# A change to a kernel

A Trainium2 kernel in raw Bass. Each change is traced through the code before it is run; then its result is given, and at the end why.

## The inputs

The reference program's inputs, by name, type and shape:

~~~text
L0_attn_x: float32 [4, 2048, 256]
L0_attn_in_proj_w: float32 [1024, 256]
L0_attn_conv_w: float32 [512, 1, 4]
L0_attn_conv_b: float32 [512]
L0_attn_x_proj_w: float32 [96, 512]
L0_attn_dt_proj_w: float32 [512, 64]
L0_attn_dt_proj_b: float32 [512]
L0_attn_A_log: float32 [512, 16]
L0_attn_out_proj_w: float32 [256, 512]
L0_ffn_Wg_DN: float32 [256, 8]
L0_ffn_Wl1_ND2H: float32 [8, 256, 1024]
L0_ffn_Wl2_NHD: float32 [8, 512, 256]
L0_c: float32 [4, 256]
L0_wmod: float32 [256, 1536]
~~~

## The kernel

This version passes the check below. Parts that the changes do not touch are left out, as marked.

~~~python
from contextlib import ExitStack
import concourse.bass as bass
from concourse import mybir
F32 = mybir.dt.float32
I32 = mybir.dt.int32
ALU = mybir.AluOpType
ACT = mybir.ActivationFunctionType
AX_X = mybir.AxisListType.X
P = 128
BATCH, SEQ, D = 4, 2048, 256
DI, DT_RANK, STATE, KCONV = 512, 64, 16, 4
NEXP, H = 8, 512
NR = NEXP - 1
T = 512
NCHUNK = BATCH * SEQ // T
CPB = SEQ // T
TT = T // P
KD = D // P
KI = DI // P
DS = 32
NSET = DI // DS
NF = P // DS
NG = STATE // NF
SPC = P // DS
RING = 8
ABANK = 3
NBANK = 2
EPS = 1e-5
BIG = 3.4028234e38
NTILE = BATCH * SEQ // P
SLOT_TILES = NTILE + NR - 1
DT_ROWS = DT_RANK + 1
PROJ = DT_ROWS + 2 * STATE
SHARED_SETS = (6, 7, 10, 11, 14, 15)
OWN_SETS = tuple(s for s in range(NSET) if s not in SHARED_SETS)
EMPTY = 1 << 20
def hold(eng, sem, value, held):
    eng.wait_ge(sem, value)
    eng.sem_inc(held, 1)
def setup_program(nc, ins, t, mod2_dram, gb_dram, wout_dram):
    with ExitStack() as ctx:
        sem = lambda n: ctx.enter_context(nc.semaphore(n))
        sb = lambda n, s: ctx.enter_context(nc.sbuf_tensor(n, s, F32))
# ... lines 44 to 47 left out
        pc = ctx.enter_context(nc.psum_tensor("pc", [P, 2 * KD, BATCH], F32))
        pr = ctx.enter_context(nc.psum_tensor("pr", [P, 2, 2, D], F32))
# ... lines 50 to 92 left out
        def _(act):
            act.wait_ge(c_loaded, 2 * 16)
            nc.scalar.activation(cs[:], cT[:], ACT.Silu).then_inc(c_silu, 1)
            act.wait_ge(a_loaded, 16)
            nc.scalar.activation(t["a"][:], t["a"][:], ACT.Exp).then_inc(a_exp, 1)
# ... lines 98 to 101 left out
                for kc in range(KD):
                    last = nc.vector.tensor_copy(csb[:, b, kc, :], cs[:, kc, b:b + 1].to_broadcast([P, P]))
            last.then_inc(c_spread, 1)
            dve.wait_ge(a_exp, 1)
            nc.vector.tensor_scalar(t["a"][:], t["a"][:], -1.0, None, ALU.mult)
            dve.wait_ge(selectors, 2 + NF)
            nc.vector.tensor_copy(t["spread"][:], t["gather"][:].unsqueeze(1).to_broadcast([P, NF, DS]))
            dve.wait_ge(w_loaded, 6 * 16)
            for j in range(KI):
                for k in range(KCONV):
                    nc.vector.tensor_scalar(t["w_conv"][:, j, k, :], t["ident"][:], t["cw"][:, j, k:k + 1], None, ALU.mult)
            dve.wait_ge(cols_ready, 1)
            nc.vector.tensor_copy(t["sa"][:], pc[:, 0:KD, :])
            nc.vector.tensor_scalar(t["ca"][:], pc[:, KD:2 * KD, :], 1.0, None, ALU.add).then_inc(cols_kept, 1)
            step = 0
            for b in range(BATCH):
                dve.wait_ge(row_ready, b + 1)
                nc.vector.tensor_copy(rows[:, 0:2, :], pr[:, 0, :, :]).then_inc(rows_step, 1)
                nc.vector.tensor_copy(mod2[:, 1, b, :], pr[:, 1, 0, :])
                nc.vector.tensor_scalar(mod2[:, 0, b, :], pr[:, 1, 1, :], 1.0, None, ALU.add).then_inc(row_kept, 1)
                dve.wait_ge(rows_step, step + 1)
                nc.vector.tensor_scalar(pos[:], rows[:, 0:2, :], 0.0, None, ALU.is_ge)
                nc.vector.tensor_scalar(rows[:, 2:4, :], rows[:, 0:2, :], -1.0, None, ALU.mult).then_inc(rows_step, 1)
                dve.wait_ge(rows_step, step + 2)
                nc.vector.tensor_tensor(rows[:, 2:4, :], rows[:, 2:4, :], rows[:, 0:2, :], ALU.max)
                nc.vector.tensor_scalar(pos[:], pos[:], 2.0, -1.0, ALU.mult, ALU.add).then_inc(rows_step, 1)
                dve.wait_ge(rows_step, step + 3)
                nc.vector.tensor_scalar(rows[:, 2:4, :], rows[:, 2:4, :], 0.25, None, ALU.max).then_inc(rows_step, 1)
                dve.wait_ge(rows_step, step + 4)
                nc.vector.tensor_tensor(ga[:, b, :], rows[:, 2, :], pos[:, 0, :], ALU.mult)
                nc.vector.tensor_tensor(mod2[:, 2, b, :], rows[:, 3, :], pos[:, 1, :], ALU.mult).then_inc(rows_step, 1)
                step += 5
                dve.wait_ge(rows_step, step)
                nc.vector.tensor_tensor(w_ga[:, b], w_raw[:], ga[:, b:b + 1, :].to_broadcast([P, KI, D]), ALU.mult).then_inc(scaled, 1)
        @block.tensor
        def _(pe):
            pe.wait_ge(c_loaded, 2 * 16)
            pe.wait_ge(c_silu, 1)
            for n in range(2 * KD):
                for kc in range(KD):
                    last = nc.tensor.matmul(pc[:, n, :], wmod[:, kc, n * P:(n + 1) * P], cs[:, kc, :],
                                            start=(kc == 0), stop=(kc == KD - 1))
            last.then_inc(cols_ready, 1)
            pe.wait_ge(c_spread, 1)
            for b in range(BATCH):
                if b:
                    pe.wait_ge(row_kept, b)
                for n, part in enumerate((2, 5, 3, 4)):
                    for kc in range(KD):
                        last = nc.tensor.matmul(pr[:, n // 2, n % 2, :], csb[:, b, kc, :], wmod[:, kc, part * D:(part + 1) * D],
                                                start=(kc == 0), stop=(kc == KD - 1))
                last.then_inc(row_ready, 1)
def mamba_program(nc, ins, t, bc_dram, x1_dram, wout_dram):
    x_in = ins["x"].rearrange("(c t p) d -> c p t d", t=TT, p=P)
    x1_out = x1_dram.rearrange("(c t p) d -> c p t d", t=TT, p=P)
    with ExitStack() as ctx:
        sem = lambda n: ctx.enter_context(nc.semaphore(n))
        sb = lambda n, s: ctx.enter_context(nc.sbuf_tensor(n, s, F32))
        ps = lambda n, s: ctx.enter_context(nc.psum_tensor(n, s, F32))
        xin = sb("xin", [P, TT, D])
        hT = xin[:].rearrange("p t d -> p (t d)").rearrange("p (k t) -> p k t", k=KD)
        stats, mv = sb("stats", [P, TT, 6]), sb("mv", [P, TT, 2])
        var, mean, rstd, shift = (sb(n, [P, TT]) for n in ("var", "mean", "rstd", "shift"))
        xpad, us, res = t["xpad"], sb("us", [P, 2, KI, T]), sb("res", [P, 2, KI, T])
        xdbl = sb("xdbl", [PROJ, T])
        delta, xres = sb("delta", [P, KI, T]), sb("xres", [P, TT, D])
        d_rep, u_rep = sb("d_rep", [P, 2, KI, T]), sb("u_rep", [P, 2, 2, T])
        b_rep, c_rep = sb("b_rep", [P, 2, NG * T]), sb("c_rep", [P, 2, NG * T])
        hs = sb("hs", [P, RING, NG, T])
        state = t["state"]
        banks = [ps(f"bank{i}", [P, T]) for i in range(NBANK)]
        y_ps, u_ps, dA = ps("y_ps", [P, T]), ps("u_ps", [P, 2, T]), ps("dA", [P, ABANK, T])
        x_loaded, stats_ready, rstd_step, shift_ready, xn_ready = sem("x_loaded"), sem("stats_ready"), sem("rstd_step"), sem("shift_ready"), sem("xn_ready")
        ln_step, hT_ready = sem("ln_step"), sem("hT_ready")
        turned, xs_made, res_made, conv_made = sem("turned"), sem("xs_made"), sem("res_made"), sem("conv_made")
        xdbl_made, dt_made, db_made, out_made = sem("xdbl_made"), sem("dt_made"), sem("db_made"), sem("out_made")
        halo_ready = sem("halo_ready")
        xs_ready, us_pre, us_ready, res_pre, res_ready = sem("xs_ready"), sem("us_pre"), sem("us_ready"), sem("res_pre"), sem("res_ready")
        xdbl_ready, bc_kept, bc_loaded = sem("xdbl_ready"), sem("bc_kept"), sem("bc_loaded")
        abs_ready, exp_ready, log_ready, delta_ready, du_ready = sem("abs_ready"), sem("exp_ready"), sem("log_ready"), sem("delta_ready"), sem("du_ready")
        drep_loaded, urep_loaded = [sem("drep_loaded0"), sem("drep_loaded1")], [sem("urep_loaded0"), sem("urep_loaded1")]
        da_ready, u_made = sem("da_ready"), sem("u_made")
        dbu_own, dbu_shared, scan_done, state_saved, hc_ready = sem("dbu_own"), sem("dbu_shared"), sem("scan_done"), sem("state_saved"), sem("hc_ready")
        y_ready, yg_ready = sem("y_ready"), sem("yg_ready")
        held, wout_loaded = sem("held"), sem("wout_loaded")
        xres_loaded, x1_ready, x1_stored = sem("xres_loaded"), sem("x1_ready"), sem("x1_stored")
        block = ctx.enter_context(nc.Block())
        N_OWN, N_SHARED = len(OWN_SETS), len(SHARED_SETS)
        plan = {0: [("T", 0), ("T", 1), ("XS", 0)], 1: [("XS", 1), ("XS", 2)], 2: [("XS", 3)], 3: [("CV", 0), ("CV", 1)],
                4: [("OP", 0), ("CV", 2)], 5: [("CV", 3), ("OP", 1)], 7: [("RS", 0), ("RS", 1)], 8: [("XP", 0), ("RS", 2)],
                9: [("RS", 3), ("DT", 0), ("DT", 1)], 10: [("DT", 2), ("DT", 3)], 12: [("DB", 0), ("DB", 1)], 13: [("DB", 2), ("DB", 3)]}
        order = [g for s in range(NSET) for g in plan.get(s, [])]
        front, back = [g for g in order if g[0] != "OP"], [g for g in order if g[0] == "OP"]
        bank_of = {g: i % NBANK for i, g in enumerate(order)}
        SUM_AT, SILU_AT, SILU_RES_AT, EXP_AT, LOG_AT, STATS_AT, RSTD_AT, DU_AT, NORM_AT = 2, 6, 9, 10, 11, 11, 10, 12, 15
        SHARED_AT = {1: (6, 7), 5: (10, 11), 9: (14, 15)}
        made = {"T": turned, "XS": xs_made, "RS": res_made, "CV": conv_made, "XP": xdbl_made, "DT": dt_made, "DB": db_made, "OP": out_made}
        kept = {"T": hT_ready, "XS": xs_ready, "RS": res_pre, "CV": us_pre, "XP": xdbl_ready, "DT": abs_ready, "DB": delta_ready, "OP": x1_ready}
        many = {"T": KD, "XS": KI, "RS": KI, "CV": KI, "XP": 1, "DT": KI, "DB": KI, "OP": 2}
        known = lambda c: isinstance(c, int)
        def count(g, c):
            chunk = 0 if c is None else c + 1 if g in front else c - 1
            return many[g[0]] * chunk + g[1] + 1
        def take_bank(pe, g, c):
            same = lambda x: bank_of[x] == bank_of[g]
            is_there = lambda x, b: x in front if known(b) and b == 0 else x in back if known(b) and b >= NCHUNK - 1 else True
            if c is None:
                before = [(x, None) for x in front[:front.index(g)] if same(x)]
            else:
                ahead = back[:back.index(g)] if known(c) and c == NCHUNK else order[:order.index(g)]
                before = [(x, c) for x in ahead if same(x) and is_there(x, c)]
                if not before:
                    earlier = c - 1 if not (known(c) and c == 0) else None
                    seq = front if earlier is None else order
                    before = [(x, earlier) for x in seq if same(x) and (earlier is None or is_there(x, earlier))]
            if before:
                x, b = before[-1]
                pe.wait_ge(kept[x[0]], count(x, b))
            return banks[bank_of[g]]
        def read_bank(eng, g, c):
            eng.wait_ge(made[g[0]], count(g, c))
            return banks[bank_of[g]]
        def bodies(eng, body):
            body(0, 0)
            body(1, 1)
            with eng.Fori(2, NCHUNK - 1 - CPB, CPB) as c:
                for i in range(CPB):
                    body(c + i if i else c, (2 + i) % CPB)
            body(NCHUNK - 2, 2)
            body(NCHUNK - 1, 3)
        has_back = lambda c: not (known(c) and c == 0)
        has_front = lambda c: not (known(c) and c == NCHUNK - 1)
        has_ahead = lambda c: not (known(c) and c >= NCHUNK - 2)
        @block.sync
        def _(sp):
            def load_x(f):
                sp.dma_start(xin[:], x_in[f]).then_inc(x_loaded, 16)
            def load_w_out(b):
                sp.dma_start(t["w_out"][:], wout_dram[b]).then_inc(wout_loaded, 16)
            def spread_bc(f, par):
                sp.wait_ge(xdbl_ready, f + 1)
                sp.dma_start(bc_dram, xdbl[DT_ROWS:PROJ, :]).then_inc(bc_kept, 16)
                hold(sp, bc_kept, 16 * f + 16, held)
                if not known(f) or f >= 2:
                    sp.wait_ge(dbu_own, N_OWN * (f - 1))
                    sp.wait_ge(dbu_shared, N_SHARED * (f - 1))
                    sp.wait_ge(hc_ready, NSET * (f - 1))
                for n, rep in enumerate((b_rep, c_rep)):
                    for nf in range(NF):
                        r = n * STATE + nf * NG
                        sp.dma_start(rep[DS * nf:DS * nf + DS, par, :],
                                     bc_dram[r:r + NG, :].rearrange("n t -> (n t)").partition_broadcast(DS)).then_inc(bc_loaded, 16)
            def spread_delta(c, q):
                hold(sp, delta_ready, KI * (c + 1), held)
                if not (known(c) and c == 0 and q < 2):
                    hold(sp, da_ready, NG * (NSET * c + KI * (q - 1)), held)
                for nf in range(NF):
                    sp.dma_start(d_rep[DS * nf:DS * nf + DS, q % 2], delta[DS * q:DS * q + DS, :, :]).then_inc(drep_loaded[q % 2], 16)
            def spread_u(c, q, par):
                hold(sp, du_ready, c + 1, held)
                if q == 3:
                    hold(sp, dbu_shared, N_SHARED * c + 2, held)
                elif not (known(c) and c == 0):
                    hold(sp, dbu_shared, N_SHARED * c - (2 if q == 2 else 0), held)
                for nf in range(NF):
                    sp.dma_start(u_rep[DS * nf:DS * nf + DS, q % 2], us[DS * q:DS * q + DS, par, 2:4, :]).then_inc(urep_loaded[q % 2], 16)
            def body(c, m):
                par = m % 2
                spread_delta(c, 1)
                spread_u(c, 1, par)
                if has_back(c):
                    if not (known(c) and c == 1):
                        hold(sp, x1_stored, 16 * (c - 1), held)
                    sp.dma_start(xres[:], x_in[c - 1]).then_inc(xres_loaded, 16)
                spread_u(c, 2, par)
                spread_delta(c, 2)
                if has_back(c):
                    if m == 0:
                        hold(sp, out_made, 2 * c, held)
                        load_w_out(c // CPB)
                    hold(sp, x1_ready, 2 * c, held)
                    sp.dma_start(x1_out[c - 1], xres[:]).then_inc(x1_stored, 16)
                spread_u(c, 3, par)
                spread_delta(c, 3)
                if has_ahead(c):
                    hold(sp, res_made, KI * (c + 2), held)
                    load_x(c + 2)
                if has_front(c):
                    spread_bc(c + 1, 1 - par)
                    spread_delta(c + 1, 0)
# ... lines 292 to 304 left out
        def _(pe):
            def group(g, c, f, par=0):
                kind, j = g
                ps_ = take_bank(pe, g, c)
                if kind == "T":
                    if j == 0:
                        pe.wait_ge(xn_ready, f + 1)
                    for tt in range(TT):
                        last = nc.tensor.transpose(ps_[:, tt * P:(tt + 1) * P], xin[:, tt, j * P:(j + 1) * P], t["ident"][:])
                elif kind in ("XS", "RS"):
                    col = j * P + (DI if kind == "RS" else 0)
                    pe.wait_ge(hT_ready, KD * f + KD)
                    for k in range(KD):
                        last = nc.tensor.matmul(ps_[:, :], t["w_in"][:, k, col:col + P], hT[:, k, :], start=(k == 0), stop=(k == KD - 1))
                elif kind == "CV":
                    pe.wait_ge(xs_ready, KI * f + j + 1)
                    for k in range(KCONV):
                        last = nc.tensor.matmul(ps_[:, :], t["w_conv"][:, j, k, :], xpad[:, j, k:k + T], start=(k == 0), stop=(k == KCONV - 1))
                elif kind == "XP":
                    pe.wait_ge(us_ready, f + 1)
                    for k in range(KI):
                        last = nc.tensor.matmul(ps_[0:PROJ, :], t["w_x"][:, k, :], us[:, 1 - par, k, :], start=(k == 0), stop=(k == KI - 1))
                elif kind in ("DT", "DB"):
                    pe.wait_ge(xdbl_ready, f + 1)
                    last = nc.tensor.matmul(ps_[:, :], t["w_dt"][:, j * P:(j + 1) * P], xdbl[0:DT_ROWS, :], start=True, stop=True)
                elif kind == "OP":
                    pe.wait_ge(yg_ready, KI * c)
                    if j == 0:
                        pe.wait_ge(wout_loaded, 16 * ((c - 1) // CPB) + 16)
                    for h in range(2):
                        for k in range(KI):
                            tt = 2 * j + h
                            last = nc.tensor.matmul(ps_[:, h * D:(h + 1) * D], res[:, 1 - par, k, tt * P:(tt + 1) * P], t["w_out"][:, k, :],
                                                    start=(k == 0), stop=(k == KI - 1))
                last.then_inc(made[kind], 1)
# ... lines 340 to 344 left out
                if not (known(c) and c == 0 and i < 2):
                    pe.wait_ge(dbu_own, N_OWN * c + i - 1)
                nc.tensor.matmul(u_ps[:, i % 2, :], t["spread"][DS * q:DS * q + DS].rearrange("p f d -> p (f d)"), us[DS * q:DS * q + DS, par, j, :],
                                 start=True, stop=True, tile_position=(DS * q, 0)).then_inc(u_made, 1)
            def sum_states(c, j):
                pe.wait_ge(hc_ready, NSET * c + SPC * (j + 1))
                if not (known(c) and c == 0 and j == 0):
                    pe.wait_ge(yg_ready, KI * c + j)
                for g in range(NG):
                    for q in range(SPC):
                        last = nc.tensor.matmul(y_ps[DS * q:DS * q + DS, :], t["gather"][:], hs[:, (SPC * j + q) % RING, g, :],
                                                start=(g == 0), stop=(g == NG - 1), skip_group_check=True,
                                                tile_position=(0, DS * q))
                last.then_inc(y_ready, 1)
            def body(c, m):
                par = m % 2
                for s in range(NSET):
                    if s + 2 in OWN_SETS:
                        spread_u(c, s + 2, par)
                    for g in plan.get(s, []):
                        if has_front(c) if g in front else has_back(c):
                            group(g, c, c + 1, par)
                    if s == SUM_AT and has_back(c):
                        sum_states(c - 1, KI - 1)
                    if s > SPC and s % SPC == SUM_AT:
                        sum_states(c, s // SPC - 1)
                    if s + 2 >= NSET and has_front(c):
                        spread_u(c + 1, s + 2 - NSET, 1 - par)
            for g in front:
                group(g, None, 0, 1)
            spread_u(0, 0, 0)
            spread_u(0, 1, 0)
            bodies(pe, body)
            sum_states(NCHUNK - 1, KI - 1)
            for g in back:
                group(g, NCHUNK, None, 0)
        @block.scalar
        def _(act):
            def halo(f, m):
                act.wait_ge(conv_made, KI * f)
                nc.scalar.activation(xpad[:, :, 0:KCONV - 1], t["none"][:] if m == 0 else xpad[:, :, T:T + KCONV - 1], ACT.Copy).then_inc(halo_ready, 1)
                act.wait_ge(halo_ready, f)
            def group(g, c, f, m, first=False):
                kind, j = g
                if kind in ("OP", "DB"):
                    return
                half, b = m % 2, f // CPB
                second = known(f) and f == 1
                if kind == "XS" and j == 0 and not first:
                    halo(f, m)
                ps_ = read_bank(act, g, c)
                if kind == "T":
                    if j == 0:
                        act.wait_ge(turned, KD * (f + 1))
                    nc.scalar.activation(hT[:, j, :], ps_[:, :], ACT.Identity, scale=t["ca"][:, j, bass.ds(b, 1)],
                                         bias=t["sa"][:, j, bass.ds(b, 1)]).then_inc(hT_ready, 1)
                elif kind == "XS":
                    nc.scalar.activation(xpad[:, j, KCONV - 1:], ps_[:, :], ACT.Copy).then_inc(xs_ready, 1)
                elif kind == "RS":
                    if j == 0 and not first and not second:
                        act.wait_ge(out_made, 2 * (f - 1))
                    nc.scalar.activation(res[:, half, j, :], ps_[:, :], ACT.Copy).then_inc(res_pre, 1)
                elif kind == "CV":
                    if j == 0 and not first and not second:
                        act.wait_ge(u_made, N_OWN * (f - 1))
                        act.wait_ge(urep_loaded[0], 16 * NF * (f - 1))
                        act.wait_ge(urep_loaded[1], 16 * NF * 2 * (f - 1))
                    nc.scalar.activation(us[:, half, j, :], ps_[:, :], ACT.Identity, bias=t["cb"][:, j:j + 1]).then_inc(us_pre, 1)
                elif kind == "XP":
                    if not first:
                        act.wait_ge(db_made, KI * f)
                        act.wait_ge(bc_kept, 16 * f)
                    nc.scalar.activation(xdbl[:, :], ps_[0:PROJ, :], ACT.Identity, bias=t["row_one"][0:PROJ, :]).then_inc(xdbl_ready, 1)
                elif kind == "DT":
                    if j == 0 and not first:
                        for i in range(2):
                            act.wait_ge(drep_loaded[i], 16 * NF * 2 * f)
                        act.wait_ge(du_ready, f)
                    nc.scalar.activation(delta[:, j, :], ps_[:, :], ACT.Abs).then_inc(abs_ready, 1)
            def exp_delta(f):
                act.wait_ge(abs_ready, KI * f + KI)
                nc.scalar.activation(delta[:], delta[:], ACT.Exp, scale=-1.0).then_inc(exp_ready, 1)
            def logs(f):
                act.wait_ge(exp_ready, f + 1)
                nc.scalar.activation(delta[:], delta[:], ACT.Ln, bias=1.0).then_inc(log_ready, 1)
            def silu_u(f, half):
                act.wait_ge(us_pre, KI * f + KI)
                nc.scalar.activation(us[:, half], us[:, half], ACT.Silu).then_inc(us_ready, 1)
            def silu_res(f, half):
                act.wait_ge(res_pre, KI * f + KI)
                nc.scalar.activation(res[:, half], res[:, half], ACT.Silu).then_inc(res_ready, 1)
            def normalize(f):
                act.wait_ge(shift_ready, f + 1)
                for tt in range(TT):
                    last = nc.scalar.activation(xin[:, tt, :], xin[:, tt, :], ACT.Identity, scale=rstd[:, tt:tt + 1], bias=shift[:, tt:tt + 1])
                last.then_inc(xn_ready, 1)
            def exps(c, s):
                q, j = divmod(s, KI)
                if j == 0:
                    act.wait_ge(drep_loaded[q % 2], 16 * NF * (2 * c + q // 2 + 1))
                for g in range(NG):
                    u = NG * s + g
                    if u >= ABANK:
                        act.wait_ge(scan_done, NG * NSET * c + u - ABANK + 1)
                    elif not (known(c) and c == 0):
                        last = max(v for v in range(NG * NSET) if v % ABANK == u)
                        act.wait_ge(scan_done, NG * NSET * (c - 1) + last + 1)
                    nc.scalar.activation(dA[:, u % ABANK, :], d_rep[:, q % 2, j, :], ACT.Exp, scale=t["a"][:, u:u + 1]).then_inc(da_ready, 1)
            def save(c, s):
                act.wait_ge(scan_done, NG * (NSET * c + s + 1))
                nc.scalar.activation(state[:, NG * s:NG * s + NG], hs[:, s % RING, :, T - 1], ACT.Copy).then_inc(state_saved, 1)
            def body(c, m):
                for s in range(NSET):
                    exps(c, s)
                    if s:
                        save(c, s - 1)
                    elif has_back(c):
                        save(c - 1, NSET - 1)
                    if has_front(c):
                        for g in plan.get(s, []):
                            group(g, c, c + 1, (m + 1) % CPB)
                        if s == SILU_AT:
                            silu_u(c + 1, (m + 1) % 2)
                        if s == SILU_RES_AT:
                            silu_res(c + 1, (m + 1) % 2)
                        if s == EXP_AT:
                            exp_delta(c + 1)
                        if s == LOG_AT:
                            logs(c + 1)
                    if s == NORM_AT and has_ahead(c):
                        normalize(c + 2)
            normalize(0)
            for g in front:
                if g == ("XP", 0):
                    silu_u(0, 0)
                group(g, None, 0, 0, first=True)
            exp_delta(0)
            logs(0)
            silu_res(0, 0)
            normalize(1)
            bodies(act, body)
            save(NCHUNK - 1, NSET - 1)
        @block.vector
        def _(dve):
            def layernorm(f):
                dve.wait_ge(x_loaded, 16 * f + 16)
                for tt in range(TT):
                    last = nc.vector.bn_stats(stats[:, tt, :], xin[:, tt, :])
                last.then_inc(ln_step, 1)
                hold(dve, ln_step, f + 1, held)
                if not (known(f) and f == 0):
                    hold(dve, xn_ready, f, held)
                for tt in range(TT):
                    last = nc.vector.bn_aggr(mv[:, tt, :], stats[:, tt, :])
                last.then_inc(stats_ready, 1)
            def add_delta(f, j, c):
                ps_ = read_bank(dve, ("DB", j), c)
                if j == 0:
                    dve.wait_ge(log_ready, f + 1)
                nc.vector.scalar_tensor_tensor(out=delta[:, j, :], in0=ps_[:, :], scalar=0.0, in1=delta[:, j, :],
                                               op0=ALU.max, op1=ALU.add).then_inc(delta_ready, 1)
            def states_in(c, s, par):
                i = OWN_SETS.index(s)
                dve.wait_ge(u_made, N_OWN * c + i + 1)
                if s % KI == 0 and not (known(c) and c == 0 and s < RING):
                    dve.wait_ge(y_ready, SPC * c + (s - RING) // KI + 1)
                if s == 0:
                    dve.wait_ge(bc_loaded, 16 * 2 * NF * (c + 1))
                nc.vector.tensor_tensor(hs[:, s % RING], u_ps[:, i % 2, :].unsqueeze(1).to_broadcast([P, NG, T]),
                                        b_rep[:, par, :].rearrange("p (g t) -> p g t", g=NG), ALU.mult).then_inc(dbu_own, 1)
            def scan_set(c, s, m):
                if s in OWN_SETS:
                    dve.wait_ge(dbu_own, N_OWN * c + OWN_SETS.index(s) + 1)
                else:
                    dve.wait_ge(dbu_shared, N_SHARED * c + SHARED_SETS.index(s) + 1)
                if m:
                    dve.wait_ge(state_saved, NSET * (c - 1) + s + 1)
                for g in range(NG):
                    u = NG * s + g
                    dve.wait_ge(da_ready, NG * NSET * c + u + 1)
                    nc.vector.tensor_tensor_scan(hs[:, s % RING, g, :], dA[:, u % ABANK, :], hs[:, s % RING, g, :], state[:, u:u + 1] if m else 0.0,
                                                 ALU.mult, ALU.add).then_inc(scan_done, 1)
            def gate_y(c, j, half):
                dve.wait_ge(y_ready, KI * c + j + 1)
                if j == 0:
                    dve.wait_ge(res_ready, c + 1)
                nc.vector.tensor_tensor(res[:, half, j, :], y_ps[:], res[:, half, j, :], ALU.mult).then_inc(yg_ready, 1)
            def residual(c, j):
                ps_ = read_bank(dve, ("OP", j), c)
                if j == 0:
                    dve.wait_ge(xres_loaded, 16 * c)
                nc.vector.tensor_tensor(xres[:, 2 * j:2 * j + 2, :], ps_[:].rearrange("p (h d) -> p h d", h=2), xres[:, 2 * j:2 * j + 2, :],
                                        ALU.add).then_inc(x1_ready, 1)
            def body(c, m):
                par = m % 2
                states_in(c, 0, par)
                for s in range(NSET):
                    if s + 1 in OWN_SETS and (s + 1) % KI:
                        states_in(c, s + 1, par)
                    scan_set(c, s, m)
                    if s + 1 in OWN_SETS and (s + 1) % KI == 0:
                        states_in(c, s + 1, par)
                    if has_ahead(c) and s == STATS_AT:
                        layernorm(c + 2)
                    if has_back(c) and s == 3:
                        gate_y(c - 1, SPC - 1, 1 - par)
                    if has_back(c) and s in (5, 6):
                        residual(c, s - 5)
                    if s > SPC and s % SPC == 3:
                        gate_y(c, s // SPC - 1, par)
                    if has_front(c) and s in (12, 13):
                        add_delta(c + 1, 2 * (s - 12), c)
                        add_delta(c + 1, 2 * (s - 12) + 1, c)
            layernorm(0)
            for j in range(KI):
                add_delta(0, j, None)
            layernorm(1)
            bodies(dve, body)
            gate_y(NCHUNK - 1, KI - 1, 1)
            residual(NCHUNK, 0)
            residual(NCHUNK, 1)
        @block.gpsimd
        def _(pool):
            def rsqrt(f):
                hold(pool, stats_ready, f + 1, held)
                nc.gpsimd.tensor_scalar(var[:], mv[:, :, 1], EPS, None, ALU.add).then_inc(rstd_step, 1)
                nc.gpsimd.tensor_scalar(mean[:], mv[:, :, 0], -1.0, None, ALU.mult).then_inc(rstd_step, 1)
                hold(pool, rstd_step, 3 * f + 2, held)
                nc.gpsimd.tensor_tensor(rstd[:], var[:], t["mhalf"][:, 0:TT], ALU.pow).then_inc(rstd_step, 1)
                hold(pool, rstd_step, 3 * f + 3, held)
                nc.gpsimd.tensor_tensor(shift[:], mean[:], rstd[:], ALU.mult).then_inc(shift_ready, 1)
            def weigh_u(f, half):
                hold(pool, delta_ready, KI * (f + 1), held)
                pool.wait_ge(us_ready, f + 1)
                pool.wait_ge(xdbl_made, f + 1)
                nc.gpsimd.tensor_tensor(us[:, half], delta[:], us[:, half], ALU.mult).then_inc(du_ready, 1)
            def states_in(c, s, par):
                i = SHARED_SETS.index(s)
                q, j = divmod(s, KI)
                hold(pool, urep_loaded[q % 2], 16 * NF * (c + 1 if q == 2 else 2 * c + (q + 1) // 2), held)
                if not (known(c) and c == 0 and s < RING):
                    pool.wait_ge(y_ready, SPC * c + q - 1)
                nc.gpsimd.tensor_tensor(hs[:, s % RING], u_rep[:, q % 2, j - 2, :].unsqueeze(1).to_broadcast([P, NG, T]),
                                        b_rep[:, par, :].rearrange("p (g t) -> p g t", g=NG), ALU.mult).then_inc(dbu_shared, 1)
            def weigh_states(c, s, par):
                hold(pool, state_saved, NSET * c + s + 1, held)
                if s == 0:
                    pool.wait_ge(bc_loaded, 16 * 2 * NF * (c + 1))
                nc.gpsimd.tensor_tensor(hs[:, s % RING, :, :], hs[:, s % RING, :, :],
                                        c_rep[:, par, :].rearrange("p (g t) -> p g t", g=NG), ALU.mult).then_inc(hc_ready, 1)
            def body(c, m):
                par = m % 2
                for s in range(NSET):
                    weigh_states(c, s, par)
                    for n in SHARED_AT.get(s, ()):
                        states_in(c, n, par)
                    if s == RSTD_AT and has_ahead(c):
                        rsqrt(c + 2)
                    if s == DU_AT and has_front(c):
                        weigh_u(c + 1, 1 - par)
            rsqrt(0)
            weigh_u(0, 0)
            rsqrt(1)
            bodies(pool, body)
def shared_program(nc, ins, t, mod2_dram, x1_dram, rows_dram, slots_dram):
    x1_in = x1_dram.rearrange("(c t p) d -> c p t d", t=TT, p=P)
    rows_out = rows_dram.rearrange("(c t p) (w d) -> w c p t d", t=TT, p=P, w=2)
    with ExitStack() as ctx:
        sem = lambda n: ctx.enter_context(nc.semaphore(n))
        sb = lambda n, s, dt=F32: ctx.enter_context(nc.sbuf_tensor(n, s, dt))
        ps = lambda n, s: ctx.enter_context(nc.psum_tensor(n, s, F32))
        mod2, wg = sb("mod2_sb", [P, 3, BATCH, D]), sb("wg_sb", [P, KD, NEXP])
        w1s, w2s = sb("w1s", [P, KD, 2 * H]), sb("w2s", [P, KI, D])
        x1, h2, h2T = sb("x1_sb", [P, 2, TT, D]), sb("h2", [P, 2, TT, D]), sb("h2T", [P, 2, KD, T])
        stats, mv, var, rstd = sb("stats2", [P, TT, 6]), sb("mv2", [P, TT, 2]), sb("var2", [P, TT]), sb("rstd2", [P, TT])
        gs = sb("gs", [P, 6, TT])
        sg, hid = sb("sg", [P, 2, T]), sb("hid", [P, KI, T])
        yg = sb("yg", [P, TT, D])
        empty = sb("empty", [P, SLOT_TILES, 2], I32)
        t_ps, a_ps, b_ps = ps("t_ps", [P, KD, T]), ps("a_ps", [P, 2, T]), ps("b_ps", [P, 2, T])
        y_ps, l_ps = ps("y2_ps", [P, 2, D]), ps("l_ps", [P, TT, NEXP])
        w_loaded, w_routed, x1_loaded = sem("w2_loaded"), sem("w_routed"), [sem("x1_loaded0"), sem("x1_loaded1")]
        held = sem("held3")
        empty_set, slots_set, ln_step, var_ready, rstd_ready = sem("empty_set"), sem("slots_set"), sem("ln2_step"), sem("var2_ready"), sem("rstd2_ready")
        h2_step, h2_ready, h2_stored = sem("h2_step"), sem("h2_ready"), [sem("h2_stored0"), sem("h2_stored1")]
        turned, h2T_ready, logits_made, logits_kept = sem("turned2"), sem("h2T_ready"), sem("logits_made"), sem("logits_kept")
        gate_step, gate_exp, gate_ready = sem("gate_step"), sem("gate_exp"), sem("gate_ready")
        z_made, silu_ready, hid_ready, y_made, y_used = sem("z_made"), sem("silu_ready"), sem("hid_ready"), sem("y_made"), sem("y_used")
        acc_ready, acc_stored = sem("acc_ready"), [sem("acc_stored0"), sem("acc_stored1")]
        block = ctx.enter_context(nc.Block())
        def bodies(eng, body):
            body(0, 0, 0, True)
            with eng.Fori(1, NCHUNK - 2, 2) as c:
                body(c, 1, (c - 1) // 2, True)
                body(c + 1, 0, (c + 1) // 2, True)
            body(NCHUNK - 1, 1, NCHUNK // 2 - 1, False)
        first = lambda c, n=1: isinstance(c, int) and c < n
        @block.sync
        def _(sp):
            def load(c, par):
                sp.dma_start(x1[:, par], x1_in[c]).then_inc(x1_loaded[par], 16)
            def body(c, par, k, more):
                if more:
                    if not first(c):
                        hold(sp, acc_stored[1 - par], 16 * ((c + 1) // 2), held)
                    load(c + 1, 1 - par)
                sp.wait_ge(h2_ready, c + 1)
                sp.dma_start(rows_out[0, c], h2[:, par]).then_inc(h2_stored[par], 16)
                sp.wait_ge(acc_ready, c + 1)
                sp.dma_start(rows_out[1, c], x1[:, par]).then_inc(acc_stored[par], 16)
# ... lines 655 to 667 left out
        def _(pool):
            def rsqrt(c):
                pool.wait_ge(var_ready, c + 1)
                nc.gpsimd.tensor_tensor(rstd[:], var[:], t["mhalf"][:, 0:TT], ALU.pow).then_inc(rstd_ready, 1)
            nc.gpsimd.memset(empty[:, :, 0], EMPTY).then_inc(empty_set, 1)
            nc.gpsimd.memset(empty[:, :, 1], 0).then_inc(empty_set, 1)
            rsqrt(0)
            bodies(pool, lambda c, par, k, more: rsqrt(c + 1) if more else None)
        @block.tensor
        def _(pe):
            def turn(c, par):
                pe.wait_ge(h2_ready, c + 1)
                for k in range(KD):
                    if not first(c):
                        pe.wait_ge(h2T_ready, KD * (c - 1) + k + 1)
                    for tt in range(TT):
                        last = nc.tensor.transpose(t_ps[:, k, tt * P:(tt + 1) * P], h2[:, par, tt, k * P:(k + 1) * P], t["ident"][:])
                    last.then_inc(turned, 1)
# ... lines 686 to 712 left out
            def body(c, par, k, more):
                logits(c, par)
                expert_in(c, par)
                if more:
                    turn(c + 1, 1 - par)
                expert_out(c)
# ... lines 719 to 723 left out
            def keep_turned(c, par):
                for k in range(KD):
                    act.wait_ge(turned, KD * c + k + 1)
                    if k == 0 and not first(c, 2):
                        act.wait_ge(z_made, KI * (c - 1))
                        act.wait_ge(logits_made, c - 1)
                    nc.scalar.activation(h2T[:, par, k, :], t_ps[:, k, :], ACT.Copy).then_inc(h2T_ready, 1)
            def body(c, par, k_, more):
                for m in range(KI):
                    act.wait_ge(z_made, KI * c + m + 1)
                    if not (first(c) and m < 2):
                        act.wait_ge(hid_ready, KI * c + m - 1)
                    nc.scalar.activation(sg[:, m % 2, :], b_ps[:, m % 2, :], ACT.Silu).then_inc(silu_ready, 1)
                if more:
                    keep_turned(c + 1, 1 - par)
                act.wait_ge(gate_step, 5 * c + 1)
                nc.scalar.activation(gs[:, 1, :], gs[:, 0, :], ACT.Exp).then_inc(gate_exp, 1)
# ... lines 741 to 748 left out
            def layernorm(c, par, k):
                dve.wait_ge(x1_loaded[par], 16 * k + 16)
                for tt in range(TT):
                    last = nc.vector.bn_stats(stats[:, tt, :], x1[:, par, tt, :])
                last.then_inc(ln_step, 1)
                hold(dve, ln_step, 2 * c + 1, held)
                for tt in range(TT):
                    last = nc.vector.bn_aggr(mv[:, tt, :], stats[:, tt, :])
                last.then_inc(ln_step, 1)
                dve.wait_ge(ln_step, 2 * c + 2)
                nc.vector.tensor_scalar(var[:], mv[:, :, 1], EPS, None, ALU.add).then_inc(var_ready, 1)
# ... lines 760 to 771 left out
            def gate_in(c):
                dve.wait_ge(logits_made, c + 1)
                nc.vector.tensor_copy(t["logits"][:, bass.ds(TT * c, TT), :], l_ps[:]).then_inc(logits_kept, 1)
                dve.wait_ge(logits_kept, c + 1)
                own = t["logits"][:, bass.ds(TT * c, TT), NR]
                nc.vector.tensor_tensor(gs[:, 0, :], own, own, ALU.subtract).then_inc(gate_step, 1)
# ... lines 778 to 786 left out
            def body(c, par, k, more):
                gate_in(c)
                for m in range(KI):
                    dve.wait_ge(silu_ready, KI * c + m + 1)
                    if m == 0 and not first(c):
                        dve.wait_ge(y_made, 2 * c)
                    nc.vector.tensor_tensor(hid[:, m, :], a_ps[:, m % 2, :], sg[:, m % 2, :], ALU.mult).then_inc(hid_ready, 1)
                    if m == 0 and more:
                        layernorm(c + 1, 1 - par, (c + 1) // 2)
                    if m == 1 and more:
                        modulate(c + 1, 1 - par, (c + 1) // 2)
                gate_out(c)
                dve.wait_ge(gate_step, 5 * c + 5)
                for tt in range(TT):
                    if tt % 2 == 0:
                        dve.wait_ge(y_made, 2 * c + tt // 2 + 1)
                    if tt == 0 and not first(c):
                        dve.wait_ge(acc_ready, c)
                    last = nc.vector.scalar_tensor_tensor(out=yg[:, tt, :], in0=y_ps[:, tt % 2, :], scalar=gs[:, 5, tt:tt + 1],
                                                          in1=mod2[:, 2, c // CPB, :], op0=ALU.mult, op1=ALU.mult)
                    if tt % 2 == 1:
                        last.then_inc(y_used, 1)
                dve.wait_ge(y_used, 2 * c + 2)
                nc.vector.tensor_tensor(x1[:, par], x1[:, par], yg[:], ALU.add).then_inc(acc_ready, 1)
# ... lines 811 to 814 left out
def routing_program(nc, t, slots_dram):
    NE = NTILE * NR
    with ExitStack() as ctx:
        sem = lambda n: ctx.enter_context(nc.semaphore(n))
        sb = lambda n, s, dt=F32: ctx.enter_context(nc.sbuf_tensor(n, s, dt))
# ... lines 820 to 827 left out
        prefix, total = (ctx.enter_context(nc.psum_tensor(n, [P, NTILE, NR], F32)) for n in ("prefix", "total"))
# ... lines 829 to 847 left out
        def _(sp):
            sp.wait_ge(scattered, 16 * NTILE)
            sp.dma_start(slots[:], slots_dram.rearrange("(p k) w -> p k w", p=P)).then_inc(loaded, 16)
            sp.wait_ge(loaded, 16)
        @block.scalar
        def _(act):
            act.wait_ge(shifted, 1)
            nc.scalar.activation(ex[:], ex[:], ACT.Exp).then_inc(exped, 1)
        @block.tensor
        def _(pe):
            pe.wait_ge(onehot, 1)
            pe.wait_ge(consts, 5)
            flat = lambda x: x[:].rearrange("p j e -> p (j e)")
            nc.tensor.matmul(flat(prefix), below[:], flat(one), start=True, stop=True)
            nc.tensor.matmul(flat(total), ones[:], flat(one), start=True, stop=True).then_inc(counted, 1)
# ... lines 863 to 865 left out
            def link(ins):
                done[0] += 1
                ins.then_inc(step, 1)
                dve.wait_ge(step, done[0])
# ... lines 870 to 919 left out
def experts_program(nc, t, rows_dram, gb_dram, out):
    NB, AHEAD = 6, 4
    with ExitStack() as ctx:
        sem = lambda n: ctx.enter_context(nc.semaphore(n))
        sb = lambda n, s, dt=F32: ctx.enter_context(nc.sbuf_tensor(n, s, dt))
        ps = lambda n, s: ctx.enter_context(nc.psum_tensor(n, s, F32))
# ... lines 926 to 936 left out
        N = SLOT_TILES
        first = lambda k, n: isinstance(k, int) and k < n
        def tile_at(k, d):
            if isinstance(k, int):
                return k + d, (k + d) % NB, (k + d) // NB
            return k + d, (2 + d) % NB, (k - 2) // NB + (2 + d) // NB
        def bodies(eng, body, straight=(SLOT_TILES - 2) % NB):
            for k in range(2):
                body(lambda d: tile_at(k, d))
            with eng.Fori(2, N - straight - NB + 1, NB) as k:
                for i in range(NB):
                    body(lambda d: tile_at(k, i + d))
            for k in range(N - straight, N):
                body(lambda d: tile_at(k, d))
# ... lines 951 to 953 left out
            def fetch(k, q, n):
                if not first(k, NB):
                    pool.wait_ge(stored[q], 16 * n)
                nc.gpsimd.tensor_copy(cur[:, q, :], t["meta"][:, k, :]).then_inc(cur_ready, 1)
                hold(pool, cur_ready, k + 1, held)
                nc.gpsimd.indirect_dma_start(rows[:, q, :], None, rows_dram, bass.IndirectOffsetOnAxis(cur[:, q, 0:1], 0)).then_inc(fetched[q], 16)
                nc.gpsimd.indirect_dma_start(gbr[:, q, :], None, gb_dram, bass.IndirectOffsetOnAxis(cur[:, q, 1:2], 0)).then_inc(fetched[q], 16)
            def store(k, q, n):
                hold(pool, out_ready, k + 1, held)
                nc.gpsimd.indirect_dma_start(out, bass.IndirectOffsetOnAxis(cur[:, q, 2:3], 0), outr[:, q, :], None,
                                             bounds_check=BATCH * SEQ - 1, oob_is_err=False).then_inc(stored[q], 16)
            def body(at):
                if not first(at(0)[0], 1):
                    store(*at(-1))
                if not is_last(at(0)[0], AHEAD):
                    fetch(*at(AHEAD))
# ... lines 970 to 977 left out
            def turn(k, q, n):
                pe.wait_ge(fetched[q], 32 * n + 32)
                if not first(k, 1):
                    pe.wait_ge(hT_ready, k)
                for i in range(KD):
                    last = nc.tensor.transpose(t_ps[:, i, :], rows[:, q, i * P:(i + 1) * P], t["ident"][:])
                last.then_inc(turned, 1)
# ... lines 985 to 994 left out
            def turn_hid(k, q):
                pe.wait_ge(hid_ready, k + 1)
                if not first(k, 1):
                    pe.wait_ge(hidT_ready, k)
                for i in range(KI):
                    last = nc.tensor.transpose(ht_ps[:, i, :], hid[:, q % 2, i * P:(i + 1) * P], t["ident"][:])
                last.then_inc(hid_turned, 1)
# ... lines 1002 to 1009 left out
            def body(at):
                k, q, n = at(0)
                if not first(k, 2):
                    expert_out(*at(-2)[:2])
                if not is_last(k, 1):
                    turn(*at(1))
                if not first(k, 1):
                    turn_hid(*at(-1)[:2])
                expert_in(k, q)
# ... lines 1019 to 1025 left out
            def keep_turned(k, q):
                act.wait_ge(turned, k + 1)
                if not first(k, 2):
                    act.wait_ge(z_made, k - 1)
                nc.scalar.activation(hT[:, q % 2], t_ps[:], ACT.Copy).then_inc(hT_ready, 1)
            def keep_hid(k, q):
                act.wait_ge(hid_turned, k + 1)
                if not first(k, 2):
                    act.wait_ge(y_made, k - 1)
                nc.scalar.activation(hidT[:, q % 2], ht_ps[:], ACT.Copy).then_inc(hidT_ready, 1)
            def body(at):
                k, q, n = at(0)
                if not first(k, 1):
                    keep_hid(*at(-1)[:2])
                if not is_last(k, 1):
                    keep_turned(k + 1, (q + 1) % NB)
                act.wait_ge(z_made, k + 1)
                if not first(k, 2):
                    act.wait_ge(hid_ready, k - 1)
                nc.scalar.activation(sg[:, q % 2, :], z[:, q % 2, 1, :], ACT.Silu).then_inc(silu_ready, 1)
# ... lines 1046 to 1050 left out
            def combine(k, q, n):
                dve.wait_ge(y_made, k + 1)
                dve.wait_ge(fetched[q], 32 * n + 32)
                nc.vector.scalar_tensor_tensor(out=outr[:, q, :], in0=y_ps[:, :], scalar=cur[:, q, 3:4].bitcast(F32), in1=gbr[:, q, :],
                                               op0=ALU.mult, op1=ALU.mult).then_inc(y_used, 1)
                dve.wait_ge(y_used, k + 1)
                nc.vector.tensor_tensor(outr[:, q, :], outr[:, q, :], rows[:, q, D:2 * D], ALU.add).then_inc(out_ready, 1)
            def body(at):
                k, q, n = at(0)
                dve.wait_ge(silu_ready, k + 1)
                if not first(k, 2):
                    dve.wait_ge(hid_turned, k - 1)
                nc.vector.tensor_tensor(hid[:, q % 2, :], z[:, q % 2, 0, :], sg[:, q % 2, :], ALU.mult).then_inc(hid_ready, 1)
                if not first(k, 1):
                    combine(*at(-1))
            bodies(dve, body)
            combine(*tile_at(N - 1, 0))
def build(nc, ins, out):
    dram = lambda n, s: nc.dram_tensor(n, s, F32, kind="Internal").ap()
    mod2_dram = dram("mod2_rows", [P, 3, BATCH, D])
    gb_dram, rows_dram = dram("gb_rows", [BATCH, D]), dram("token_rows", [BATCH * SEQ, 2 * D])
    slots_dram = nc.dram_tensor("slots_list", [P * SLOT_TILES, 2], I32, kind="Internal").ap()
    bc_dram, x1_dram = dram("bc_rows", [2 * STATE, T]), dram("x1", [BATCH * SEQ, D])
    wout_dram = dram("w_out_rows", [BATCH, P, KI, D])
    with ExitStack() as ctx:
        sb = lambda n, s: ctx.enter_context(nc.sbuf_tensor(n, s, F32))
        keep = {"ident": sb("ident", [P, P]), "mhalf": sb("mhalf", [P, 8])}
        with ExitStack() as inner:
            sb = lambda n, s: inner.enter_context(nc.sbuf_tensor(n, s, F32))
            t = keep | {
                "gather": sb("gather", [P, DS]), "spread": sb("spread", [P, NF, DS]), "state": sb("state", [P, NSET * NG]), "xpad": sb("xpad", [P, KI, T + KCONV - 1]),
                "a": sb("a", [P, NSET * NG]), "cw": sb("cw", [P, KI, KCONV]), "cb": sb("cb", [P, KI]), "row_one": sb("row_one", [P, 1]),
                "w_in": sb("w_in", [P, KD, 2 * DI]), "w_x": sb("w_x", [P, KI, PROJ]), "w_dt": sb("w_dt", [DT_ROWS, DI]),
                "w_out": sb("w_out", [P, KI, D]), "w_conv": sb("w_conv", [P, KI, KCONV, P]), "sa": sb("sa", [P, KD, BATCH]),
# ... lines 1085 to 1087 left out
        with ExitStack() as inner:
            sb = lambda n, s, dt=F32: inner.enter_context(nc.sbuf_tensor(n, s, dt))
# ... lines 1090 to 1094 left out
def laid_out(x):
# ... lines 1096 to 1099 left out
    return {
# ... lines 1101 to 1104 left out
        "w_dt": c(np.concatenate([a["L0_attn_dt_proj_w"].T, a["L0_attn_dt_proj_b"][None]])),
        "a_cols": c(a["L0_attn_A_log"].reshape(KI, SPC, DS, NF, NG).transpose(3, 2, 1, 0, 4).reshape(P, NSET * NG)),
        "w_out": c(by_group(a["L0_attn_out_proj_w"].T)), "wg": c(a["L0_ffn_Wg_DN"]), "w1": c(a["L0_ffn_Wl1_ND2H"]), "w2": c(a["L0_ffn_Wl2_NHD"]),
        "c": c(a["L0_c"].reshape(BATCH, KD, P).transpose(2, 1, 0)), "wmod": c(a["L0_wmod"]),
    }
def kernel(**inputs):
# ... lines 1111 to 1114 left out
    ins = {k[3:]: nc.dram_tensor(k, v.shape, mybir.dt.from_np(v.dtype), kind="ExternalInput").ap() for k, v in arrays.items()}
    out = nc.dram_tensor("out", [BATCH * SEQ, D], F32, kind="ExternalOutput").ap()
# ... lines 1117 to 1120 left out
~~~

## The check

Each version is built for the chip and then run in the instruction-level simulator with its race detector on. The run must end, and the outputs must be finite and agree with the reference within bounds. A version can fail by a data race, a semaphore race, a deadlock, NaN or inf, wrong values, a read of memory that it has not written, or a refusal by the build. The simulator fills memory that was never written with NaN and refuses most reads of bytes that still belong to an earlier tile.

## Change 1, to the kernel above

~~~diff
--- before.py
+++ after.py
@@ -187,13 +187,17 @@
         xres_loaded, x1_ready, x1_stored = sem("xres_loaded"), sem("x1_ready"), sem("x1_stored")
         block = ctx.enter_context(nc.Block())
         N_OWN, N_SHARED = len(OWN_SETS), len(SHARED_SETS)
-        plan = {0: [("T", 0), ("T", 1), ("XS", 0)], 1: [("XS", 1), ("XS", 2)], 2: [("XS", 3)], 3: [("CV", 0), ("CV", 1)],
-                4: [("OP", 0), ("CV", 2)], 5: [("CV", 3), ("OP", 1)], 7: [("RS", 0), ("RS", 1)], 8: [("XP", 0), ("RS", 2)],
-                9: [("RS", 3), ("DT", 0), ("DT", 1)], 10: [("DT", 2), ("DT", 3)], 12: [("DB", 0), ("DB", 1)], 13: [("DB", 2), ("DB", 3)]}
+        plan = {0: [("T", 0), ("T", 1)], 1: [("XS", 0), ("XS", 1)], 2: [("XS", 2), ("XS", 3)], 3: [("CV", 0)], 4: [("CV", 1), ("CV", 2)],
+                5: [("CV", 3), ("OP", 0)], 6: [("RS", 0), ("OP", 1)], 7: [("XP", 0)], 8: [("DT", 0), ("DT", 1)], 9: [("DT", 2), ("DT", 3)],
+                10: [("RS", 1)], 11: [("DB", 0), ("DB", 1)], 12: [("DB", 2), ("DB", 3)], 13: [("RS", 2), ("RS", 3)]}
+        evict = {1: [("T", 0), ("T", 1)], 2: [("XS", 0), ("XS", 1)], 3: [("XS", 2), ("XS", 3)], 4: [("CV", 0)], 5: [("CV", 1), ("CV", 2)],
+                 6: [("CV", 3)], 7: [("RS", 0)], 8: [("XP", 0)], 9: [("DT", 0), ("DT", 1)], 10: [("DT", 2), ("DT", 3)], 11: [("RS", 1)],
+                 14: [("RS", 2), ("RS", 3)]}
+        RESIDUAL_AT, DELTA_AT = {6: (0,), 7: (1,)}, {11: (0, 1), 12: (2, 3)}
         order = [g for s in range(NSET) for g in plan.get(s, [])]
         front, back = [g for g in order if g[0] != "OP"], [g for g in order if g[0] == "OP"]
         bank_of = {g: i % NBANK for i, g in enumerate(order)}
-        SUM_AT, SILU_AT, SILU_RES_AT, EXP_AT, LOG_AT, STATS_AT, RSTD_AT, DU_AT, NORM_AT = 2, 6, 9, 10, 11, 11, 10, 12, 15
+        SUM_AT, SILU_AT, SILU_RES_AT, EXP_AT, LOG_AT, STATS_AT, RSTD_AT, DU_AT, NORM_AT = 2, 7, 15, 10, 10, 12, 12, 12, 15
         SHARED_AT = {1: (6, 7), 5: (10, 11), 9: (14, 15)}
         made = {"T": turned, "XS": xs_made, "RS": res_made, "CV": conv_made, "XP": xdbl_made, "DT": dt_made, "DB": db_made, "OP": out_made}
         kept = {"T": hT_ready, "XS": xs_ready, "RS": res_pre, "CV": us_pre, "XP": xdbl_ready, "DT": abs_ready, "DB": delta_ready, "OP": x1_ready}
@@ -444,6 +448,11 @@
                     act.wait_ge(drep_loaded[q % 2], 16 * NF * (2 * c + q // 2 + 1))
                 for g in range(NG):
                     u = NG * s + g
+                    if g == NG - 1:
+                        if s:
+                            save(c, s - 1)
+                        elif has_back(c):
+                            save(c - 1, NSET - 1)
                     if u >= ABANK:
                         act.wait_ge(scan_done, NG * NSET * c + u - ABANK + 1)
                     elif not (known(c) and c == 0):
@@ -456,12 +465,8 @@
             def body(c, m):
                 for s in range(NSET):
                     exps(c, s)
-                    if s:
-                        save(c, s - 1)
-                    elif has_back(c):
-                        save(c - 1, NSET - 1)
                     if has_front(c):
-                        for g in plan.get(s, []):
+                        for g in evict.get(s, []):
                             group(g, c, c + 1, (m + 1) % CPB)
                         if s == SILU_AT:
                             silu_u(c + 1, (m + 1) % 2)
@@ -478,8 +483,9 @@
                 if g == ("XP", 0):
                     silu_u(0, 0)
                 group(g, None, 0, 0, first=True)
-            exp_delta(0)
-            logs(0)
+                if g == ("DT", KI - 1):
+                    exp_delta(0)
+                    logs(0)
             silu_res(0, 0)
             normalize(1)
             bodies(act, body)
@@ -548,13 +554,14 @@
                         layernorm(c + 2)
                     if has_back(c) and s == 3:
                         gate_y(c - 1, SPC - 1, 1 - par)
-                    if has_back(c) and s in (5, 6):
-                        residual(c, s - 5)
+                    if has_back(c):
+                        for j in RESIDUAL_AT.get(s, ()):
+                            residual(c, j)
                     if s > SPC and s % SPC == 3:
                         gate_y(c, s // SPC - 1, par)
-                    if has_front(c) and s in (12, 13):
-                        add_delta(c + 1, 2 * (s - 12), c)
-                        add_delta(c + 1, 2 * (s - 12) + 1, c)
+                    if has_front(c):
+                        for j in DELTA_AT.get(s, ()):
+                            add_delta(c + 1, j, c)
             layernorm(0)
             for j in range(KI):
                 add_delta(0, j, None)
~~~

### Trace

1. The hunks, in order.
- `plan` is re-cut. It sets the PE order of T, XS, CV, RS, XP, DT, DB and OP, and through `bank_of` the use of the two PSUM banks.
- `evict` is new and sets the ACT slots that copy banks out. `RESIDUAL_AT` and `DELTA_AT` set the DVE slots of `residual` and `add_delta`.
- Constants: SILU_AT 6→7, SILU_RES_AT 9→15, LOG_AT 11→10, STATS_AT 11→12, RSTD_AT 10→12. EXP_AT 10, DU_AT 12 and NORM_AT 15 stay.
- `save` moves from after `exps` to before its last unit (state, hs, scan_done, state_saved).
- The ACT body walks `evict` instead of `plan`.
- ACT prologue: `exp_delta(0)` and `logs(0)` run right after DT 3 instead of after all of `front`.
- DVE body: `residual` and `add_delta` are driven by the two dictionaries.

2. Bank map. `order` by index: T0 0, T1 1, XS0 2, XS1 3, XS2 4, XS3 5, CV0 6, CV1 7, CV2 8, CV3 9, OP0 10, RS0 11, OP1 12, XP 13, DT0 14, DT1 15, DT2 16, DT3 17, RS1 18, DB0 19, DB1 20, DB2 21, DB3 22, RS2 23, RS3 24. Even indices take bank 0 and odd ones bank 1. `take_bank` waits on the `kept` semaphore of the nearest earlier group on the same bank.

3. Prologue. Does ACT meet PE in the same order? PE runs `front`: CV3, RS0 (waits us_pre 4), XP (waits res_pre 1 and us_ready 1), DT0 to DT3, RS1 (waits abs_ready 3), DB0 (abs_ready 4), DB1 (res_pre 2), DB2 (delta_ready 1), DB3 (delta_ready 2), RS2 (delta_ready 3), RS3 (delta_ready 4). ACT runs CV3, RS0, `silu_u(0, 0)`, XP, DT0 to DT3, exp, log, RS1, then RS2 and RS3.
DVE runs `layernorm(0)` and then `add_delta(0, 0..3)`, which need db_made and log_ready 1. With the logs still after all of `front`, ACT would sit at RS2 waiting for res_made 3, which needs delta_ready 3, which needs the logs. The moved call removes that cycle. `exp_delta` still waits `abs_ready, KI * f + KI` = 4, all increments of DT 0 to 3. The prologue closes.

4. `save` inside `exps`. At g = 3 of set s, ACT waits for scan_done 4s within the chunk; the next line waits for u − 3 + 1 = 4s + 1, which is stronger. DVE reaches 4s scans with dA units up to 4s − 1, already produced. For s = 0, `save(c - 1, 15)` waits for 64c; the sets of chunk c−1 need no exponent of chunk c. `scan_set` waits `state_saved, NSET * (c - 1) + s + 1` before reading state, and state_saved is still incremented in set order. No cycle or lost order arises here.

5. Chunk 0, front of the body (no OP, since `has_back(0)` is false). T0, T1 at PE slot 0, ACT slot 1. XS0, XS1 at 1, ACT slot 2. XS2 and XS3 at PE slot 2, ACT slot 3. CV0 is slot 3 against 4, CV1 and CV2 4 against 5, CV3 5 against 6. RS0 waits for CV3's us_pre and is copied at ACT slot 7. `silu_u` at slot 7 then waits for us_pre 8, which the four CV copies have met, and XP follows at ACT slot 8. DT0/DT1 are at ACT slot 9, DT2/DT3 at 10, followed by exp and log in that same slot. Each ACT eviction comes after its PE group and its semaphore orders the pair.

6. A middle chunk with OP. RS0's copy at ACT slot 7 waits `out_made, 2 * (f - 1)`, that is both OP groups of chunk c−1. PE issues OP0, RS0, OP1. OP1 (bank 0) waits for OP0's x1_ready from `residual(c, 0)` at DVE slot 6. XP (bank 1) waits for RS0's res_pre and comes after OP1 on PE, so ACT's wait is on something earlier in PE's order. DT0 waits for `residual(c, 1)` at DVE slot 7, whose dA units ACT emits in `exps(c, 7)` before it needs DT0 at slot 9. This part moves.

7. The x tile. `hT` is a view of `xin`, so the next x may be loaded only after all RS groups have read it. SP closes that: `hold(sp, res_made, KI * (c + 2), held)` then `load_x(c + 2)`. The RS groups now finish at PE slot 13 where the old plan ended them at slot 9. Is the consumer of that load placed late enough? `layernorm(f)` begins `dve.wait_ge(x_loaded, 16 * f + 16)`, and the DVE body calls `layernorm(c + 2)` at s = 12.

8. Numbers for c = 0. `layernorm(2)` waits for x_loaded 48. Body c loads x for c+2, so the setup part of SP, left out, accounts for x 0 and x 1, giving 32. The third increment is `load_x(2)` in body 0, after res_made 8, meaning RS3 of chunk 1.

9. What does RS2 of chunk 1 need? It is index 23, bank 1. `ahead` is `order[:23]`; with c = 0 only front groups pass `is_there`. The last on bank 1 is DB2 (21). The wait is `delta_ready` ≥ `count(("DB", 2), 0)` = 4·1 + 2 + 1 = 7. RS3 (bank 0) needs DB3's 8.

10. Who makes delta_ready 7? It is `add_delta(1, 2, 0)`, from `DELTA_AT` at s = 12. In the DVE body at s = 12 the text order is `scan_set`, then `if has_ahead(c) and s == STATS_AT: layernorm(c + 2)`, and only later `for j in DELTA_AT.get(s, ())`. Slot 11 supplies just j = 0 and 1, so delta_ready stands at 6.

11. The loop therefore closes: DVE in `layernorm(2)` waits for x_loaded 48; SP waits for res_made 8; PE at RS2 waits for delta_ready 7; that increment is behind DVE's own wait. The Trainium skill's architecture overview gives each engine its own instruction stream, with synchronization only through semaphores, and the wait is a blocking one in the DVE stream, so `add_delta` cannot pass it. In the old code STATS_AT was 11 and RS3 was made at slot 9 before any DB group, so no such loop existed.

12. Can another engine break it? delta_ready is incremented only in `add_delta`, res_made only by RS groups, and x_loaded only by `load_x`. No timing alternative exists.

13. Remaining places. `silu_res` at ACT slot 15 waits for res_pre 8, also downstream of RS2, so it stalls with the rest. RSTD_AT 12 in `rsqrt(c + 2)` precedes `weigh_u(c + 1)` on the pool at slot 12. `rsqrt(2)` waits for stats_ready 3 from the blocked layernorm, a further engine held by the same loop. No new tensor or operand form is added; the added calls reuse existing instructions.

14. Weighing. The prologue, the moved `save`, the bank order and the OP exchange close by their waits, and no unordered access was found before DVE slot 12 of chunk 0. The cycle of steps 8 to 11 is met there on every schedule. The forecast is that the run stops in the first chunk with DVE, SP and PE waiting on each other.

Verdict before the run: it deadlocks (chance of passing: 2 in 100).

### Result

The version deadlocked.

~~~text
DeadlockException: Deadlock detected!
simulate(): machine quiescent with 21 timeline(s) still parked — deadlock:
  core 0 I-1320: parked on SemWait { wait: SyncWait { sync_type: semaphore, id: 143, ant_name: Some("delta_ready"), wait_mode: sem_ge_imm, wait_value: Some(7), wait_reg: None }, receive_overhead_ns: 12 }
  core 0 I-3267: parked on SemWait { wait: SyncWait { sync_type: semaphore, id: 153, ant_name: Some("scan_done"), wait_mode: sem_ge_imm, wait_value: Some(53), wait_reg: None }, receive_overhead_ns: 8 }
  core 0 I-341: parked on SemWait { wait: SyncWait { sync_type: semaphore, id: 125, ant_name: Some("res_made"), wait_mode: sem_ge_imm, wait_value: Some(8), wait_reg: None }, receive_overhead_ns: 0 }
[cut]
~~~

## Trying a fix

Steps 8 to 11 found this: I-1320 parks on `delta_ready` 7, I-341 on `res_made` 8, and ACT's `scan_done` 53 follows from the stalled DVE. The message is cut. `layernorm` must follow all four `add_delta` calls; `STATS_AT` 13 supplies that and keeps the new bank plan.

~~~diff
--- before.py
+++ after.py
@@ -198,5 +198,5 @@
         front, back = [g for g in order if g[0] != "OP"], [g for g in order if g[0] == "OP"]
         bank_of = {g: i % NBANK for i, g in enumerate(order)}
-        SUM_AT, SILU_AT, SILU_RES_AT, EXP_AT, LOG_AT, STATS_AT, RSTD_AT, DU_AT, NORM_AT = 2, 7, 15, 10, 10, 12, 12, 12, 15
+        SUM_AT, SILU_AT, SILU_RES_AT, EXP_AT, LOG_AT, STATS_AT, RSTD_AT, DU_AT, NORM_AT = 2, 7, 15, 10, 10, 13, 12, 12, 15
         SHARED_AT = {1: (6, 7), 5: (10, 11), 9: (14, 15)}
         made = {"T": turned, "XS": xs_made, "RS": res_made, "CV": conv_made, "XP": xdbl_made, "DT": dt_made, "DB": db_made, "OP": out_made}
~~~

DVE now makes `delta_ready` 8 before it waits for x 2, so RS2 and RS3 run and SP loads. The pool's `rsqrt` at slot 12 waits for DVE slot 13, which needs nothing from later pool work: sets 14 and 15 are made at pool slot 9. `weigh_u` then precedes the next chunk's `spread_u`. Sums of chunk c at PE slot 14 come before that. A later hidden cycle or race remains the small risk. Chance of passing: 88 in 100.

The patched version passed the check.

The run confirms that `STATS_AT` 13 cures the cycle and that the OP exchange closes; it was not run on a chip. The new plan stays; `layernorm` runs one DVE slot later, and the pool's `rsqrt`, with `weigh_u` behind it, waits on it there as it did in the passing kernel. Calling `layernorm` after the `DELTA_AT` loop at slot 12 would also break the cycle by the printed waits; that was not run. That `weigh_u` precedes the `spread_u` of PE likely rests on a `du_ready` wait in left-out lines; the `spread_u` of SP shows such a wait. No other hunk was tested alone.

## Why change 1 failed

Each engine has its own instruction stream, as the architecture page of the Trainium skill describes, and a blocking wait holds back what follows it in that stream, so it must not precede there an increment on which it depends. In the passing kernel RS2 and RS3 run at slots 8 and 9, and their banks wait on RS1 and XP, not on a DB group. A chip would hang too, since no schedule supplies the missing increment.

The trace in hindsight. The forecast was right, and steps 8 to 11 decided it. The DVE wait for `x_loaded` is not in the part of the message shown; the count of finished scans places DVE after set 12. Step 8 rested on left-out SP lines for the loads of x 0 and 1, and a stop at exactly this point agrees with them. The failing run reached set 13 on ACT, so the prologue of step 3 and the chunk-0 front of step 5 did not block. The OP exchange of step 6, which starts with chunk 1, was first reached by the patched version, whose pass bears it out. Step 13's pool order, `rsqrt` before `weigh_u`, also held there unchanged.

To carry over. When producer groups are moved later in a bank rotation, follow the load gated on their last increment to its consumer, and check that this blocking wait does not precede, on its own engine, an increment that the moved groups' bank wait needs.
